# First full version of a hand-synchronised, software-pipelined gated cross-attention plus top-2 MoE block over batch pairs

A Trainium2 kernel in raw Bass, reviewed for correctness before it was run.

## The reference

~~~python
import numpy as np
import jax
import jax.numpy as jnp
def _softmax(x, axis=-1):
    return jax.nn.softmax(x, axis=axis)
def _gelu(x):
    return jax.nn.gelu(x, approximate=True)
def _silu(x):
    return jax.nn.silu(x)
def _sigmoid(x):
    return jax.nn.sigmoid(x)
def _layernorm(x, axis=-1, eps=1e-05):
    m = jnp.mean(x, axis=axis, keepdims=True)
    v = jnp.var(x, axis=axis, keepdims=True)
    return (x - m) / jnp.sqrt(v + eps)
def _scatter_add(tgt, idx, src, axis=0):
    return tgt.at[idx].add(src)
def _segment_sum(src, seg, n):
    return jax.ops.segment_sum(src, seg, n)
kernel_name = 'mk_flamingo_gated_d1_seqx_r8_f5b7fb'
def setup_inputs(seed: int=0):
    np.random.seed(seed)
    _w = jnp.asarray
    def _rec_inputs():
        import jax
        import jax.numpy as jnp
        _rk = jax.random.key(seed)
        x = -0.0002928 + 1 * jax.random.normal(jax.random.fold_in(_rk, 1), (32, 64, 256), jnp.float32)
        _lenS = 64 - jax.random.randint(jax.random.fold_in(_rk, 7), (32,), 0, max(1, 64 // 4) + 1, jnp.int32)
        _lenS2 = 64 - jax.random.randint(jax.random.fold_in(_rk, 8), (32,), 0, max(1, 64 // 4) + 1, jnp.int32)
        _ctx_2048P = jax.random.normal(jax.random.fold_in(_rk, 11), (32, 16, 256), jnp.float32)
        _ctx_2048c = jax.random.dirichlet(jax.random.fold_in(_rk, 511), 0.3 * jnp.ones((16,), jnp.float32), (32, 64))
        _ctx_2048t = jnp.einsum('bsk,bkd->bsd', _ctx_2048c, _ctx_2048P)
        _ctx_2048t = _ctx_2048t * jax.lax.rsqrt(jnp.mean(jnp.square(_ctx_2048t)) + 1e-12) * 0.953939
        ctx_2048 = -1.39393e-06 + 0.999914 * (_ctx_2048t + 0.3 * jax.random.normal(jax.random.fold_in(_rk, 611), (32, 64, 256), jnp.float32))
        _g = jax.random.normal(jax.random.fold_in(_rk, 9001), (2, 1), jnp.float32)
        _g = jnp.sign(_g) * jnp.maximum(jnp.abs(_g), 1.0) + (_g == 0) * 1.0
        g_xattn = _g[0]
        g_ffn = _g[1]
        return (x, ctx_2048, g_xattn, g_ffn)
    x, ctx_2048, g_xattn, g_ffn = _rec_inputs()
    def _L0_xattn_setup():
        import math
        import jax, jax.numpy as jnp
        import numpy as np
        N_HEADS = 8
        CHANNELS = 64
        K_CH = CHANNELS // N_HEADS
        THETA = 10000.0
        def _rope_freqs(length, dim):
            inv_freq = 1.0 / THETA ** (jnp.arange(0, dim, 2, dtype=jnp.float32) / dim)
            f = jnp.arange(length, dtype=jnp.float32)[:, None] * inv_freq[None, :]
            return jnp.concatenate([f, f], axis=-1)
        def _apply_rotary(pos, t):
            half = t.shape[-1] // 2
            rot = jnp.concatenate([-t[..., half:], t[..., :half]], axis=-1)
            return t * jnp.cos(pos) + rot * jnp.sin(pos)
        def _proj(inp, W, b):
            return jnp.einsum('oc,bct->bot', W, inp) + b[None, :, None]
        key = jax.random.key(seed)
        ks = jax.random.split(key, 10)
        B, C, T = (4, CHANNELS, 256)
        bound = math.sqrt(6.0 / (C + C))
        def w(k):
            return jax.random.uniform(k, (C, C), jnp.float32, -bound, bound)
        return {'x': jax.random.normal(ks[0], (B, C, T), jnp.float32), 'c': jax.random.normal(ks[1], (B, C, T), jnp.float32), 'Wq': w(ks[2]), 'bq': jnp.zeros((C,), jnp.float32), 'Wk': w(ks[3]), 'bk': jnp.zeros((C,), jnp.float32), 'Wv': w(ks[4]), 'bv': jnp.zeros((C,), jnp.float32), 'Wo': w(ks[5]), 'bo': jnp.zeros((C,), jnp.float32)}
    _L0_xattn_all = _L0_xattn_setup()
    _L0_xattn_in = {k: v for k, v in _L0_xattn_all.items() if k in ('Wq', 'bq', 'Wk', 'bk', 'Wv', 'bv', 'Wo', 'bo')}
    del _L0_xattn_all
    def _L0_ffn_setup():
        import jax, jax.numpy as jnp
        import numpy as np
        TOP_K = 2
        key = jax.random.key(seed)
        ks = jax.random.split(key, 5)
        B, T, D, E, H = (4, 256, 256, 8, 176)
        s = 1.0 / np.sqrt(D)
        sh = 1.0 / np.sqrt(H)
        return {'x': jax.random.normal(ks[0], (B, T, D), dtype=jnp.float32), 'Wg': jax.random.normal(ks[1], (E, D), dtype=jnp.float32) * s, 'W1': jax.random.normal(ks[2], (E, H, D), dtype=jnp.float32) * s, 'W2': jax.random.normal(ks[3], (E, H, D), dtype=jnp.float32) * s, 'W3': jax.random.normal(ks[4], (E, D, H), dtype=jnp.float32) * sh}
    _L0_ffn_all = _L0_ffn_setup()
    _L0_ffn_in = {k: v for k, v in _L0_ffn_all.items() if k in ('Wg', 'W1', 'W2', 'W3')}
    del _L0_ffn_all
    return {'x': x, 'ctx_2048': ctx_2048, 'g_xattn': g_xattn, 'g_ffn': g_ffn, 'L0_xattn_Wq': _L0_xattn_in['Wq'], 'L0_xattn_bq': _L0_xattn_in['bq'], 'L0_xattn_Wk': _L0_xattn_in['Wk'], 'L0_xattn_bk': _L0_xattn_in['bk'], 'L0_xattn_Wv': _L0_xattn_in['Wv'], 'L0_xattn_bv': _L0_xattn_in['bv'], 'L0_xattn_Wo': _L0_xattn_in['Wo'], 'L0_xattn_bo': _L0_xattn_in['bo'], 'L0_ffn_Wg': _L0_ffn_in['Wg'], 'L0_ffn_W1': _L0_ffn_in['W1'], 'L0_ffn_W2': _L0_ffn_in['W2'], 'L0_ffn_W3': _L0_ffn_in['W3']}
def reference(x, ctx_2048, g_xattn, g_ffn, L0_xattn_Wq, L0_xattn_bq, L0_xattn_Wk, L0_xattn_bk, L0_xattn_Wv, L0_xattn_bv, L0_xattn_Wo, L0_xattn_bo, L0_ffn_Wg, L0_ffn_W1, L0_ffn_W2, L0_ffn_W3):
    import jax
    import jax.numpy as jnp
    def _L0_xattn_ref(x, c, Wq, bq, Wk, bk, Wv, bv, Wo, bo):
        import math
        import jax, jax.numpy as jnp
        import numpy as np
        N_HEADS = 8
        CHANNELS = 64
        K_CH = CHANNELS // N_HEADS
        THETA = 10000.0
        def _rope_freqs(length, dim):
            inv_freq = 1.0 / THETA ** (jnp.arange(0, dim, 2, dtype=jnp.float32) / dim)
            f = jnp.arange(length, dtype=jnp.float32)[:, None] * inv_freq[None, :]
            return jnp.concatenate([f, f], axis=-1)
        def _apply_rotary(pos, t):
            half = t.shape[-1] // 2
            rot = jnp.concatenate([-t[..., half:], t[..., :half]], axis=-1)
            return t * jnp.cos(pos) + rot * jnp.sin(pos)
        def _proj(inp, W, b):
            return jnp.einsum('oc,bct->bot', W, inp) + b[None, :, None]
        b, _, t_t = x.shape
        t_s = c.shape[2]
        q_emb = _rope_freqs(t_t, K_CH)
        k_emb = _rope_freqs(t_s, K_CH)
        def split_heads(t):
            return t.reshape(b, N_HEADS, K_CH, t.shape[2]).transpose(0, 1, 3, 2)
        q = split_heads(_proj(x, Wq, bq))
        k = split_heads(_proj(c, Wk, bk))
        v = split_heads(_proj(c, Wv, bv))
        q = _apply_rotary(q_emb, q)
        k = _apply_rotary(k_emb, k)
        scores = jnp.einsum('bhtc,bhsc->bhts', q, k) / math.sqrt(K_CH)
        p_attn = jax.nn.softmax(scores, axis=-1)
        out = jnp.einsum('bhts,bhsc->bhtc', p_attn, v)
        out = out.transpose(0, 1, 3, 2).reshape(b, N_HEADS * K_CH, t_t)
        return _proj(out, Wo, bo)
    def _L0_ffn_ref(x, Wg, W1, W2, W3):
        import jax, jax.numpy as jnp
        import numpy as np
        TOP_K = 2
        E = Wg.shape[0]
        scores = jnp.einsum('btd,ed->bte', x, Wg)
        topk_s, topk_i = jax.lax.top_k(scores, TOP_K)
        probs = jax.nn.softmax(topk_s, axis=-1)
        onehot = (topk_i[..., None] == jnp.arange(E)).astype(x.dtype)
        w = jnp.einsum('btk,btke->bte', probs, onehot)
        y = jnp.zeros_like(x)
        for e in range(E):
            h = jax.nn.silu(jnp.einsum('btd,hd->bth', x, W1[e])) * jnp.einsum('btd,hd->bth', x, W2[e])
            y = y + w[..., e:e + 1] * jnp.einsum('bth,dh->btd', h, W3[e])
        return y
    x = x + jnp.tanh(g_xattn[0]) * _L0_xattn_ref(_layernorm(x, axis=-1), ctx_2048, L0_xattn_Wq, L0_xattn_bq, L0_xattn_Wk, L0_xattn_bk, L0_xattn_Wv, L0_xattn_bv, L0_xattn_Wo, L0_xattn_bo)
    x = x + jnp.tanh(g_ffn[0]) * _L0_ffn_ref(_layernorm(x, axis=-1), L0_ffn_Wg, L0_ffn_W1, L0_ffn_W2, L0_ffn_W3)
    return x
_drawn_inputs = setup_inputs
def setup_inputs(seed=0):
    import zlib
    import numpy as np
    out = dict(_drawn_inputs(seed))
    spreads = {'L0_xattn_bq': (0.0, 0.1),
     'L0_xattn_bk': (0.0, 0.1),
     'L0_xattn_bv': (0.0, 0.1),
     'L0_xattn_bo': (0.0, 0.1)}
    factors = {}
    for name, (base, spread) in spreads.items():
        noise = np.random.default_rng([zlib.crc32(name.encode()), seed]).standard_normal(out[name].shape)
        drawn = base * np.exp(spread * noise) if base else spread * noise
        out[name] = jnp.asarray(drawn.astype(out[name].dtype))
    for name, factor in factors.items():
        out[name] = (out[name] * factor).astype(out[name].dtype)
    return out
~~~

## The kernel

A first version; none has passed the check yet.

The kernel computes the whole gated block (layernorm, rotary cross-attention, residual, layernorm, top-2 mixture of experts, residual) for 32 batches, taken two at a time on 128 partitions. Scores run as float32r matmuls on high/low split operands. The row maximum is folded into the transposed score matmul through two extra contraction rows, so the exponential needs no separate subtraction. Attention for one pair overlaps the expert phase of the two pairs before it. Each engine has its own instruction stream with explicit semaphores, and a dynamic loop covers the steady state between unrolled ends.

~~~python
from contextlib import ExitStack
import numpy as np
import concourse.bass as bass
from concourse import mybir
F32 = mybir.dt.float32
F32R = mybir.dt.float32r
U32 = mybir.dt.uint32
ALU = mybir.AluOpType
ACT = mybir.ActivationFunctionType
AX = mybir.AxisListType
B, C, T = 32, 64, 256
HEADS, KCH = 8, 8
E, HID = 8, 176
P = 128
PAIRS = B // 2
GH = 4
GPP = 2 * HEADS // GH
GROUPS = PAIRS * GPP
TC = T // P
SCALE = float(KCH) ** -0.5
EPS = 1e-5
FCH = E * HID // P
UP = 2 * HID
ROUTES = 9
MROW = 3 * KCH
C_COS, C_SIN, C_SEL, C_ID, C_ONE, C_IOTA = 0, T, 2 * T, 2 * T + 16 * P, 2 * T + 17 * P, 2 * T + 17 * P + 1
C_ALL = C_IOTA + E
def constants():
    inv = np.float32(1.0) / np.power(np.float32(10000.0), np.arange(0, KCH, 2, dtype=np.float32) / np.float32(KCH))
    f = np.arange(T, dtype=np.float32)[:, None] * inv.astype(np.float32)[None, :]
    f = np.concatenate([f, f], axis=-1)
    sign = np.where(np.arange(KCH) < KCH // 2, -1.0, 1.0).astype(np.float32)
    out = np.zeros((P, C_ALL), np.float32)
    out[:, C_COS:C_COS + T] = np.tile(np.cos(f).T, (P // KCH, 1))
    out[:, C_SIN:C_SIN + T] = np.tile((np.sin(f) * sign).T, (P // KCH, 1))
    rows = ((0, 1), (2,), (0, 2), (1,))
    sel = np.zeros((P, 4, GPP, P), np.float32)
    for kind in range(4):
        for g in range(GPP):
            for j in range(GH):
                for r in rows[kind]:
                    for c in range(KCH):
                        sel[g * GH * KCH + j * KCH + c, kind, g, 32 * j + r * KCH + c] = 1.0
    out[:, C_SEL:C_SEL + 16 * P] = sel.reshape(P, 16 * P)
    out[:, C_ID:C_ID + P] = np.eye(P, dtype=np.float32)
    for j in range(GH):
        out[32 * j + MROW:32 * j + MROW + 2, C_ONE] = 1.0
    out[:, C_IOTA:C_IOTA + E] = np.arange(E, dtype=np.float32)
    return out
class Pair:
    def __init__(self, v, least=None):
        self.v, self.least, self.known = v, least, least is None
    def __add__(self, n):
        return Pair(self.v + n, None if self.known else self.least + n)
    def __sub__(self, n):
        return Pair(self.v - n, None if self.known else self.least - n)
def build(nc, x, ctx_in, w_proj, w_o, vecs, bv, gates, w_up, w_down, const, out):
    x_d = x.rearrange("(n b) c t -> n (b c) t", b=2)
    c_d = ctx_in.rearrange("(n b) c t -> n (b c) t", b=2)
    o_d = out.rearrange("(n b) c t -> n (b c) t", b=2)
    with ExitStack() as stack:
        def sb(name, shape, dt=F32):
            return stack.enter_context(nc.sbuf_tensor(name, shape, dt))
        def bank(name):
            return stack.enter_context(nc.psum_tensor(name, [P, 512], F32))
        def sem(name):
            return stack.enter_context(nc.semaphore(name))
        cst = sb("cst", [P, C_ALL])
        cosT, sinT = cst[:, C_COS:C_COS + T], cst[:, C_SIN:C_SIN + T]
        ident = cst[:, C_ID:C_ID + P]
        m_rows_one = cst[:, C_ONE:C_ONE + 1]
        iota8 = cst[:, C_IOTA:C_IOTA + E]
        sel_r = sb("sel_r", [P, 4, GPP, P], F32R)
        ident_r = sb("ident_r", [P, P], F32R)
        wp = sb("wp", [P, 5, P])
        wo = sb("wo", [P, 2, C])
        vec = sb("vec", [P, 5])
        bvb = sb("bvb", [P, TC, 2 * HEADS, KCH])
        gts = sb("gts", [P, 2])
        tg = sb("tg", [P, 2])
        tgo = sb("tgo", [P, 1])
        tgh = sb("tgh", [P, 1])
        wup = sb("wup", [P, 2, E + E * UP])
        wdn = sb("wdn", [P, FCH, T])
        xt = sb("xt", [P, 2, T])
        ct = sb("ct", [P, 2, T])
        stats = sb("stats", [P, 6])
        mv = sb("mv", [P, 2])
        rstd = sb("rstd", [P, 1])
        xn = sb("xn", [P, T])
        rot_a = sb("rot_a", [P, 2, T])
        rot_b = sb("rot_b", [P, 2, T])
        roped = sb("roped", [P, 2, T])
        qk_hi = sb("qk_hi", [P, 2, 2, T], F32R)
        qk_lo = sb("qk_lo", [P, 2, 2, T], F32R)
        vE = sb("vE", [P, 2, TC, 2 * HEADS, 32])
        xres = sb("xres", [P, 2, T])
        qS = sb("qS", [P, 2, T], F32R)
        qM = sb("qM", [P, 2, T], F32R)
        kM = sb("kM", [P, 2, GH, T], F32R)
        negm = sb("negm", [P, GH, TC])
        mpl = sb("mpl", [P, TC, P], F32R)
        probs = sb("probs", [P, 2, GH, TC, T])
        powers = sb("powers", [P, 2])
        veps, veps2 = sb("veps", [P, 1]), sb("veps2", [P, 1])
        den, rden = sb("den", [P, T]), sb("rden", [P, T])
        att = sb("att", [P, GPP, T])
        x1 = sb("x1", [P, 2, T])
        stats2 = sb("stats2", [P, 6])
        mv2 = sb("mv2", [P, 2])
        rstd2 = sb("rstd2", [P, 1])
        xn2 = sb("xn2", [P, T])
        xT2 = sb("xT2", [P, 2, P])
        sc8 = sb("sc8", [P, E])
        top8 = sb("top8", [P, 8])
        idx8 = sb("idx8", [P, 8], U32)
        idxf = sb("idxf", [P, 2])
        rt = sb("rt", [P, 8])
        oh = sb("oh", [P, 2, E])
        wts = sb("wts", [P, E])
        th = sb("th", [P, 2, HID])
        ug = sb("ug", [P, 2, HID])
        hid = sb("hid", [P, E * HID])
        hT = sb("hT", [P, FCH, P])
        s_bank = [bank("s_bank0"), bank("s_bank1")]
        st_bank = [bank("st_bank0"), bank("st_bank1")]
        pv_bank = bank("pv_bank")
        up_bank = [bank("up_bank0"), bank("up_bank1")]
        misc = bank("misc")
        w_in = sem("w_in")
        x_in = [sem("x_in0"), sem("x_in1")]
        stored = [sem("stored0"), sem("stored1")]
        zeroed = sem("zeroed")
        tanh_g = sem("tanh_g")
        gates_ready = sem("gates_ready")
        consts_r = sem("consts_r")
        q_proj, k_proj, v_proj = sem("q_proj"), sem("k_proj"), sem("v_proj")
        stacked, scored, scoredT = sem("stacked"), sem("scored"), sem("scoredT")
        m_turned, pv_done, o_done = sem("m_turned"), sem("pv_done"), sem("o_done")
        x2_turned, up_done, h_turned, y_done = sem("x2_turned"), sem("up_done"), sem("h_turned"), sem("y_done")
        stack_copied, exp_done = sem("stack_copied"), sem("exp_done")
        x2_copied, sc_copied, tanh_done = sem("x2_copied"), sem("sc_copied"), sem("tanh_done")
        h_copied, dexp_done = sem("h_copied"), sem("dexp_done")
        ln1, ln2 = sem("ln1"), sem("ln2")
        q_roped, k_roped, v_copied = sem("q_roped"), sem("k_roped"), sem("v_copied")
        reduced, m_split, m_added = sem("reduced"), sem("m_split"), sem("m_added")
        den_spread, inverted, normed, x1_done = sem("den_spread"), sem("inverted"), sem("normed"), sem("x1_done")
        top2, u_done, h_done, y_added = sem("top2"), sem("u_done"), sem("h_done"), sem("y_added")
        root1, root2, pool_consts = sem("root1"), sem("root2"), sem("pool_consts")
        q_split, k_split, xres_done, routed = sem("q_split"), sem("k_split"), sem("xres_done"), sem("routed")
        W_DMAS = 2 * 2 + HEADS + 7
        LOOP_FROM = 2
        LOOP_TO = PAIRS - 2
        def wait(eng, s, p, per, plus):
            if p.known:
                if per * p.v + plus > 0:
                    eng.wait_ge(s, per * p.v + plus)
            else:
                assert per * p.least + plus > 0, (s, per, plus, p.least)
                eng.wait_ge(s, p.v * per + plus if plus else p.v * per)
        def settled(eng):
            eng.wait_ge(zeroed, 1)
        def bodies(eng, body):
            body(Pair(0), 0)
            body(Pair(1), 1)
            with eng.Fori(LOOP_FROM // 2, LOOP_TO // 2) as i:
                body(Pair(i * 2, LOOP_FROM), 0)
                body(Pair(i * 2 + 1, LOOP_FROM + 1), 1)
            for p in range(LOOP_TO, PAIRS + 2):
                body(Pair(p), p % 2)
        def at(p, low, high):
            if p.known:
                return low <= p.v <= high
            assert low <= LOOP_FROM and high >= LOOP_TO - 1
            return True
        def scores_here(p):
            return at(p, 0, PAIRS - 1)
        def before_here(p, g):
            return at(p, 0 if g else 1, PAIRS if g == 0 else PAIRS - 1)
        def norm_here(p, g):
            return at(p, 0 if g > 1 else 1, PAIRS if g < 2 else PAIRS - 1)
        def next_here(p):
            return at(p, 0, PAIRS - 2)
        def prev_here(p):
            return at(p, 1, PAIRS)
        def prev2_here(p):
            return at(p, 2, PAIRS + 1)
        def wait_input(eng, p, par):
            wait(eng, x_in[par], p, 16, 32 - 16 * par)
        def wait_stored(eng, p, par):
            wait(eng, stored[par], p, 8, 16 - 8 * par)
        block = stack.enter_context(nc.Block())
        @block.sync
        def _(sp):
            def load(p, par):
                wait(sp, xres_done, p, 1, -1)
                wait(sp, ln1, p, 3, -3)
                wait(sp, v_proj, p, 1, -1)
                settled(sp)
                sp.dma_start(xt[:, par, :], x_d[p.v, :, :]).then_inc(x_in[par], 16)
                sp.dma_start(ct[:, par, :], c_d[p.v, :, :]).then_inc(x_in[par], 16)
            load(Pair(0), 0)
            sp.wait_ge(zeroed, 1)
            for b in range(2):
                sp.dma_start(wp[b * C:(b + 1) * C, :, b * C:(b + 1) * C],
                             w_proj.rearrange("c (n o) -> c n o", n=5)).then_inc(w_in, 16)
            sp.dma_start(vec[:], vecs).then_inc(w_in, 16)
            sp.dma_start(cst[:], const).then_inc(w_in, 16)
            load(Pair(1), 1)
            sp.dma_start(gts[:], gates.to_broadcast([P, 2])).then_inc(w_in, 16)
            sp.dma_start(bvb[:].rearrange("p s h c -> p (s h c)"), bv.to_broadcast([P, TC * 2 * C])).then_inc(w_in, 16)
            for h in range(HEADS):
                g, j = divmod(h, GH)
                sp.dma_start(wo[32 * j:32 * j + KCH, g, :], w_o[h * KCH:(h + 1) * KCH, :]).then_inc(w_in, 16)
            sp.dma_start(wup[:], w_up.rearrange("(k p) n -> p k n", p=P)).then_inc(w_in, 16)
            sp.dma_start(wdn[:], w_down.rearrange("(k p) n -> p k n", p=P)).then_inc(w_in, 16)
            def body(p, par):
                if prev2_here(p):
                    wait(sp, y_added, p, 1, -1)
                    settled(sp)
                    sp.dma_start(o_d[(p - 2).v, :, :], x1[:, par, :]).then_inc(stored[par], 16)
                if at(p, 0, PAIRS - 3):
                    if prev2_here(p):
                        wait_stored(sp, p - 2, par)
                    load(p + 2, par)
            bodies(sp, body)
            sp.wait_ge(stored[0], 16 * (PAIRS // 2))
            sp.wait_ge(stored[1], 16 * (PAIRS // 2))
        @block.tensor
        def _(pe):
            def score(p, g, h):
                G4 = 4 * g + h
                par = g % 2
                if h == 0:
                    wait(pe, stack_copied, p, 4, g + 1)
                wait(pe, reduced, p, 16, G4 - 1)
                for t in range(TC):
                    mm = pe.matmul(s_bank[h % 2][:, t * T:(t + 1) * T], qS[:, par, t * P:(t + 1) * P],
                                   kM[:, par, h, :], start=True, stop=True)
                mm.then_inc(scored, 1)
            def score_t(p, g, h):
                n = 4 * (g - 1) + h
                par = (g - 1) % 2
                if h == 0:
                    wait(pe, m_added, p, 4, g)
                wait(pe, exp_done, p, 16, n - 1)
                for s in range(TC):
                    mm = pe.matmul(st_bank[h % 2][:, s * T:(s + 1) * T], kM[:, par, h, s * P:(s + 1) * P],
                                   qM[:, par, :], start=True, stop=True)
                mm.then_inc(scoredT, 1)
            def weigh(p, g):
                par = (g - 1) % 2
                vpar = PARITY[0] if g else 1 - PARITY[0]
                gg = (g - 1) % GPP
                wait(pe, exp_done, p, 16, 4 * g)
                wait(pe, m_added, p, 4, g + 1) if scores_here(p) else None
                wait(pe, normed, p, 4, g - 2)
                for s in range(TC):
                    for j in range(GH):
                        mm = pe.matmul(pv_bank[32 * j:32 * j + 32, (gg % 2) * T:(gg % 2) * T + T],
                                       vE[:, vpar, s, gg * GH + j, :], probs[:, par, j, s, :],
                                       start=(s == 0), stop=(s == TC - 1))
                mm.then_inc(pv_done, 1)
            def turn_m(p, g):
                wait(pe, m_split, p, 8, 2 * g + 2)
                wait(pe, normed, p, 4, g - 1)
                for t in range(TC):
                    mm = pe.matmul(pv_bank[:, (g % 2) * T + t * P:(g % 2) * T + (t + 1) * P], mpl[:, t, :],
                                   ident_r[:], start=True, stop=True)
                mm.then_inc(m_turned, 1)
            def stack_qk(p, g, par):
                if g == 0:
                    wait(pe, q_split, p, 3, 3)
                    wait(pe, k_split, p, 3, 3)
                for n in range(2):
                    for part, src in enumerate((qk_hi, qk_lo)):
                        mm = pe.matmul(misc[:, n * T:(n + 1) * T], sel_r[:, 2 * n + part, g, :], src[:, par, n, :],
                                       start=(part == 0), stop=(part == 1))
                mm.then_inc(stacked, 1)
            def project(p, par, n):
                src = xn[:] if n == 0 else ct[:, par, :]
                if n == 0:
                    wait(pe, ln1, p, 3, 3)
                else:
                    wait_input(pe, p, par)
                for r in range(2):
                    mm = pe.matmul(misc[:, r * T:(r + 1) * T], wp[:, 2 * n + r, :], src, start=True, stop=True)
                mm.then_inc(q_proj if n == 0 else k_proj, 1)
            def project_v(p, par):
                for s in range(TC):
                    mm = pe.matmul(misc[:, s * P:(s + 1) * P], ct[:, par, s * P:(s + 1) * P], wp[:, 4, :],
                                   start=True, stop=True)
                mm.then_inc(v_proj, 1)
            def project_o(p):
                wait(pe, normed, p, 4, 4)
                for g in range(2):
                    for b in range(2):
                        mm = pe.matmul(misc[b * C:(b + 1) * C, 0:T], wo[:, g, :], att[:, 2 * b + g, :],
                                       start=(g == 0), stop=(g == 1))
                mm.then_inc(o_done, 1)
            def turn_x2(p):
                wait(pe, ln2, p, 3, 3)
                wait(pe, y_added, p, 1, 0)
                for k in range(2):
                    mm = pe.transpose(up_bank[1][:, k * P:(k + 1) * P], xn2[:, k * P:(k + 1) * P], ident)
                mm.then_inc(x2_turned, 1)
            def up(p, e):
                if e == 0:
                    wait(pe, x2_copied, p, 1, 1)
                wait(pe, h_done, p, 8, e - 1)
                cols = (0, E + UP) if e == 0 else (E + e * UP, E + (e + 1) * UP)
                at_ = 0 if e == 0 else E
                for k in range(2):
                    mm = pe.matmul(up_bank[e % 2][:, at_:E + UP], xT2[:, k, :], wup[:, k, cols[0]:cols[1]],
                                   start=(k == 0), stop=(k == 1))
                mm.then_inc(up_done, 1)
            def turn_h(p, r):
                if r == 0:
                    wait(pe, h_done, p, 8, 8)
                else:
                    wait(pe, h_copied, p, 3, r)
                for k in range(4 * r, min(4 * r + 4, FCH)):
                    mm = pe.transpose(up_bank[1][:, (k % 4) * P:(k % 4 + 1) * P], hid[:, k * P:(k + 1) * P], ident)
                mm.then_inc(h_turned, 1)
            def down(p):
                wait(pe, h_copied, p, 3, 3)
                for k in range(FCH):
                    mm = pe.matmul(up_bank[1][:, 0:T], hT[:, k, :], wdn[:, k, :], start=(k == 0), stop=(k == FCH - 1))
                mm.then_inc(y_done, 1)
            PARITY = [0]
            def body(p, par):
                PARITY[0] = par
                for g in range(GPP):
                    for h in range(GH):
                        if scores_here(p):
                            score(p, g, h)
                        if before_here(p, g):
                            score_t(p, g, h)
                        if prev2_here(p):
                            if g == 0 and h < 3:
                                up(p - 2, 5 + h)
                            if g == 1 and h < 3:
                                turn_h(p - 2, h)
                        if prev_here(p):
                            if g == 1 and h == 2:
                                if scores_here(p):
                                    wait(pe, stack_copied, p, 4, 2)
                                if next_here(p):
                                    wait(pe, q_roped, p, 1, 2)
                                project_o(p - 1)
                            if g == 2 and h == 0:
                                turn_x2(p - 1)
                            if g == 2 and h > 1:
                                up(p - 1, h - 2)
                            if g == 3 and h < 3:
                                up(p - 1, 2 + h)
                        if prev2_here(p) and g == 1 and h == 3:
                            down(p - 2)
                    if scores_here(p):
                        if g == 0:
                            wait(pe, stack_copied, p, 4, 1)
                            stack_qk(p, 1, par)
                        elif g == 1:
                            if prev_here(p):
                                wait(pe, x1_done, p, 1, 0)
                            elif next_here(p):
                                wait(pe, q_roped, p, 1, 2)
                            stack_qk(p, 2, par)
                        elif g == 2:
                            wait(pe, k_roped, p, 1, 2) if next_here(p) else wait(pe, stack_copied, p, 4, 3)
                            stack_qk(p, 3, par)
                        elif next_here(p):
                            wait(pe, v_copied, p, 1, 2)
                            stack_qk(p + 1, 0, 1 - par)
                        turn_m(p, g)
                    if next_here(p) and g < 3:
                        wait(pe, stack_copied, p, 4, g + 2)
                        if g < 2:
                            project(p + 1, 1 - par, g)
                        else:
                            project_v(p + 1, 1 - par)
                    if before_here(p, g):
                        weigh(p, g)
            pe.wait_ge(w_in, 16 * W_DMAS)
            pe.wait_ge(zeroed, 1)
            project(Pair(0), 0, 0)
            pe.wait_ge(q_roped, 1)
            project(Pair(0), 0, 1)
            pe.wait_ge(k_roped, 1)
            project_v(0, 0)
            pe.wait_ge(v_copied, 1)
            pe.wait_ge(consts_r, 1)
            stack_qk(Pair(0), 0, 0)
            bodies(pe, body)
        @block.scalar
        def _(act):
            def expo(p, g, h):
                n = 4 * (g - 1) + h
                wait(act, scoredT, p, 16, n + 1)
                wait(act, pv_done, p, 4, g - 2)
                nc.scalar.activation(probs[:, (g - 1) % 2, h, :, :].rearrange("p s t -> p (s t)"), st_bank[h % 2][:],
                                     ACT.Exp, scale=SCALE).then_inc(exp_done, 1)
            def copy_stack(p, g):
                par = g % 2
                wait(act, stacked, p, 4, g + 1)
                wait(act, scoredT, p, 16, 4 * (g - 1))
                wait(act, m_added, p, 4, g - 1)
                nc.scalar.activation(qS[:, par, :], misc[:, 0:T], ACT.Identity)
                for j in range(GH):
                    rows = slice(32 * j, 32 * j + 32)
                    last = nc.scalar.activation(kM[rows, par, j, :], misc[rows, T:2 * T], ACT.Identity,
                                                bias=m_rows_one[rows, :])
                last.then_inc(stack_copied, 1)
            def tanh(p, e):
                wait(act, up_done, p, 8, e + 1)
                wait(act, u_done, p, 8, e - 1)
                nc.scalar.activation(th[:, e % 2, :], up_bank[e % 2][:, E:E + HID], ACT.Tanh,
                                     scale=0.5).then_inc(tanh_done, 1)
            def body(p, par):
                for g in range(GPP):
                    for h in range(GH):
                        if before_here(p, g):
                            expo(p, g, h)
                        if prev2_here(p):
                            if g == 0 and h < 3:
                                tanh(p - 2, 5 + h)
                            if g == 1 and h < 3:
                                wait(act, h_turned, p - 2, 3, h + 1)
                                n = min(4, FCH - 4 * h) * P
                                nc.scalar.activation(hT[:, 4 * h:4 * h + n // P, :].rearrange("p k t -> p (k t)"),
                                                     up_bank[1][:, 0:n], ACT.Identity).then_inc(h_copied, 1)
                        if prev_here(p):
                            if g == 2 and h == 0:
                                wait(act, x2_turned, p, 1, 0)
                                wait(act, up_done, p, 8, -8)
                                nc.scalar.activation(xT2[:].rearrange("p k t -> p (k t)"), up_bank[1][:, 0:2 * P],
                                                     ACT.Identity).then_inc(x2_copied, 1)
                            if g == 2 and h == 2:
                                wait(act, up_done, p, 8, -7)
                                wait(act, top2, p, 2, -2)
                                nc.scalar.activation(sc8[:], up_bank[0][:, 0:E], ACT.Identity).then_inc(sc_copied, 1)
                            if g == 2 and h > 1:
                                tanh(p - 1, h - 2)
                            if g == 3 and h < 3:
                                tanh(p - 1, 2 + h)
                    if scores_here(p):
                        if g < 3:
                            copy_stack(p, g + 1)
                        elif next_here(p):
                            copy_stack(p + 1, 0)
                    if prev_here(p) and g == 2:
                        wait(act, routed, p, ROUTES, -ROUTES + 1)
                        nc.scalar.activation(rt[:, 1:2], rt[:, 0:1], ACT.Exp).then_inc(dexp_done, 1)
            act.wait_ge(w_in, 16 * W_DMAS)
            nc.scalar.activation(tg[:], gts[:], ACT.Tanh).then_inc(tanh_g, 1)
            act.wait_ge(zeroed, 2)
            copy_stack(Pair(0), 0)
            bodies(act, body)
        @block.vector
        def _(dve):
            def ln_step(s, rooted, k, p, src, mid, agg, inv, dst):
                if k == 0:
                    nc.vector.bn_stats(mid[:], src).then_inc(s, 1)
                elif k == 1:
                    wait(dve, s, p, 3, 1)
                    settled(dve)
                    nc.vector.bn_aggr(agg[:], mid[:]).then_inc(s, 1)
                else:
                    wait(dve, rooted, p, 2, 2)
                    nc.vector.tensor_scalar(dst[:], src, agg[:, 0:1], inv[:, 0:1], ALU.subtract,
                                            ALU.mult).then_inc(s, 1)
            def norm_x(p, par, k):
                if k == 0:
                    wait_input(dve, p, par)
                if k == 2:
                    wait(dve, q_proj, p, 1, 0)
                ln_step(ln1, root1, k, p, xt[:, par, :], stats, mv, rstd, xn)
            def norm_x1(p, par, k):
                if k == 0:
                    wait(dve, x1_done, p, 1, 1)
                if k == 2:
                    wait(dve, x2_turned, p, 1, 0)
                ln_step(ln2, root2, k, p, x1[:, par, :], stats2, mv2, rstd2, xn2)
            def rope(p, n):
                wait(dve, q_proj if n == 0 else k_proj, p, 1, 1)
                wait(dve, q_split if n == 0 else k_split, p, 3, -2)
                nc.vector.scalar_tensor_tensor(rot_a[:, n, :], misc[:, 0:T], vec[:, 2 * n:2 * n + 1], cosT,
                                               ALU.add, ALU.mult)
                nc.vector.scalar_tensor_tensor(rot_b[:, n, :], misc[:, T:2 * T], vec[:, 2 * n + 1:2 * n + 2], sinT,
                                               ALU.add, ALU.mult).then_inc(q_roped if n == 0 else k_roped, 1)
            def copy_v(p, par):
                wait(dve, v_proj, p, 1, 1)
                wait(dve, pv_done, p, 4, -4)
                nc.vector.tensor_tensor(vE[:, par, :, :, 0:KCH],
                                        misc[:, 0:T].rearrange("p (s h c) -> p s h c", s=TC, c=KCH), bvb[:],
                                        ALU.add).then_inc(v_copied, 1)
            def row_max(p, g, h):
                wait(dve, scored, p, 16, 4 * g + h + 1)
                nc.vector.tensor_reduce(negm[:, h, :], s_bank[h % 2][:].rearrange("p (t s) -> p t s", t=TC), AX.X,
                                        ALU.max, negate=True).then_inc(reduced, 1)
            def split_m(p, g, k):
                if k == 0:
                    wait(dve, reduced, p, 16, 4 * g + 4)
                    wait(dve, m_turned, p, 4, g)
                else:
                    wait(dve, m_split, p, 8, 2 * g + 1)
                hi = mpl[:, :, MROW::32]
                lo = mpl[:, :, MROW + 1::32]
                src = negm[:].rearrange("p h t -> p t h")
                if k == 0:
                    nc.vector.tensor_copy(hi, src).then_inc(m_split, 1)
                else:
                    nc.vector.tensor_tensor(lo, src, hi.bitcast(F32), ALU.subtract).then_inc(m_split, 1)
            def add_m(p, g):
                wait(dve, m_turned, p, 4, g + 1)
                wait(dve, scoredT, p, 16, 4 * (g - 1))
                nc.vector.tensor_tensor(qM[:, g % 2, :], pv_bank[:, (g % 2) * T:(g % 2) * T + T],
                                        qS[:, g % 2, :].bitcast(F32), ALU.add).then_inc(m_added, 1)
            SPREAD = [KCH] * 32
            def normalise(p, g, k):
                half = (g % 2) * T
                o = pv_bank[:, half:half + T]
                if k == 0:
                    wait(dve, pv_done, p, 4, g - 1)
                    settled(dve)
                    nc.vector.stream_shuffle(den[:], o, SPREAD).then_inc(den_spread, 1)
                elif k == 1:
                    wait(dve, den_spread, p, 4, g - 1)
                    nc.vector.reciprocal(rden[:], den[:]).then_inc(inverted, 1)
                else:
                    wait(dve, inverted, p, 4, g - 1)
                    wait(dve, o_done, p, 1, -1)
                    nc.vector.tensor_tensor(att[:, (g - 2) % GPP, :], o, rden[:], ALU.mult).then_inc(normed, 1)
            def glu_a(p, e):
                wait(dve, tanh_done, p, 8, e + 1)
                nc.vector.scalar_tensor_tensor(ug[:, e % 2, :], th[:, e % 2, :], 1.0, up_bank[e % 2][:, E:E + HID],
                                               ALU.add, ALU.mult).then_inc(u_done, 1)
            def glu_b(p, e):
                wait(dve, u_done, p, 8, e + 1)
                if e == 0:
                    wait(dve, routed, p, ROUTES, ROUTES)
                    wait(dve, h_turned, p, 3, 0)
                nc.vector.scalar_tensor_tensor(hid[:, e * HID:(e + 1) * HID], ug[:, e % 2, :], wts[:, e:e + 1],
                                               up_bank[e % 2][:, E + HID:E + UP], ALU.mult,
                                               ALU.mult).then_inc(h_done, 1)
            def body(p, par):
                for g in range(GPP):
                    for h in range(GH):
                        if scores_here(p):
                            row_max(p, g, h)
                        if norm_here(p, g) and h < 3:
                            normalise(p, g, h)
                        if g == 0 and next_here(p) and h != 2:
                            norm_x(p + 1, 1 - par, min(h, 2))
                        if prev2_here(p):
                            if g == 0:
                                if h < 3 :
                                    if h == 0:
                                        glu_b(p - 2, 4)
                                if h > 0:
                                    glu_a(p - 2, 4 + h)
                                    glu_b(p - 2, 4 + h)
                            if g == 2 and h == 0:
                                wait(dve, y_done, p, 1, -1)
                                nc.vector.tensor_tensor(x1[:, par, :], up_bank[1][:, 0:T], x1[:, par, :],
                                                        ALU.add).then_inc(y_added, 1)
                        if prev_here(p):
                            if g == 1 and h == 2:
                                wait(dve, o_done, p, 1, 0)
                                wait(dve, xres_done, p, 1, 0)
                                if p.known and p.v >= 3:
                                    wait_stored(dve, p - 3, 1 - par)
                                nc.vector.scalar_tensor_tensor(x1[:, 1 - par, :], misc[:, 0:T], tg[:, 0:1],
                                                               xres[:, 1 - par, :], ALU.mult,
                                                               ALU.add).then_inc(x1_done, 1)
                            if g == 2 and h == 3:
                                glu_a(p - 1, 0)
                            if g == 3:
                                glu_b(p - 1, h)
                                glu_a(p - 1, h + 1)
                    if scores_here(p):
                        split_m(p, g, 0)
                    if g == 1 and prev_here(p):
                        norm_x1(p - 1, 1 - par, 0)
                    if scores_here(p):
                        split_m(p, g, 1)
                    if g == 1 and prev_here(p):
                        norm_x1(p - 1, 1 - par, 1)
                    if g == 2 and prev_here(p):
                        wait(dve, sc_copied, p, 1, 0)
                        wait(dve, routed, p, ROUTES, -ROUTES)
                        settled(dve)
                        nc.vector.max(top8[:], sc8[:]).then_inc(top2, 1)
                    if scores_here(p):
                        add_m(p, g)
                    if g == 2 and prev_here(p):
                        wait(dve, top2, p, 2, -1)
                        settled(dve)
                        nc.vector.max_index(idx8[:], top8[:], sc8[:]).then_inc(top2, 1)
                        glu_a(p - 1, 1)
                    if next_here(p):
                        if g < 2:
                            rope(p + 1, g)
                        elif g == 2:
                            copy_v(p + 1, 1 - par)
                    if g == 1 and prev_here(p):
                        norm_x1(p - 1, 1 - par, 2)
            nc.vector.memset(wp[:], 0.0)
            nc.vector.memset(wo[:], 0.0).then_inc(zeroed, 1)
            nc.vector.memset(mpl[:].bitcast(F32), 0.0)
            nc.vector.memset(vE[:], 1.0)
            nc.vector.memset(kM[:].bitcast(F32), 0.0).then_inc(zeroed, 1)
            dve.wait_ge(w_in, 16 * W_DMAS)
            for k in range(3):
                norm_x(Pair(0), 0, k)
            nc.vector.tensor_copy(sel_r[:], cst[:, C_SEL:C_SEL + 16 * P].rearrange("p (a b c) -> p a b c", a=4, b=GPP))
            nc.vector.tensor_copy(ident_r[:], ident).then_inc(consts_r, 1)
            dve.wait_ge(tanh_g, 1)
            nc.vector.tensor_scalar(tgo[:], vec[:, 4:5], tg[:, 0:1], None, ALU.mult)
            nc.vector.tensor_scalar(tgh[:], tg[:, 1:2], 0.5, None, ALU.mult).then_inc(gates_ready, 1)
            dve.wait_ge(zeroed, 2)
            rope(Pair(0), 0)
            rope(Pair(0), 1)
            copy_v(Pair(0), 0)
            bodies(dve, body)
        @block.gpsimd
        def _(pool):
            def split_qk(p, par, n):
                s = q_split if n == 0 else k_split
                wait(pool, q_roped if n == 0 else k_roped, p, 1, 1)
                nc.gpsimd.tensor_tensor(roped[:, n, :], rot_a[:, n, :], rot_b[:, n, :], ALU.add).then_inc(s, 1)
                wait(pool, s, p, 3, 1)
                wait(pool, stacked, p, 4, -4)
                settled(pool)
                nc.gpsimd.tensor_copy(qk_hi[:, par, n, :], roped[:, n, :]).then_inc(s, 1)
                wait(pool, s, p, 3, 2)
                nc.gpsimd.tensor_tensor(qk_lo[:, par, n, :], roped[:, n, :], qk_hi[:, par, n, :].bitcast(F32),
                                        ALU.subtract).then_inc(s, 1)
            def residual(p, par):
                wait_input(pool, p, par)
                wait(pool, x1_done, p, 1, -1)
                settled(pool)
                nc.gpsimd.tensor_scalar(xres[:, par, :], xt[:, par, :], tgo[:, 0:1], None,
                                        ALU.add).then_inc(xres_done, 1)
            def inverse_root(p, s, done, agg, shifted, inv):
                wait(pool, s, p, 3, 2)
                settled(pool)
                nc.gpsimd.tensor_scalar(shifted[:], agg[:, 1:2], EPS, None, ALU.add).then_inc(done, 1)
                wait(pool, done, p, 2, 1)
                nc.gpsimd.tensor_tensor(inv[:], shifted[:], powers[:, 0:1], ALU.pow).then_inc(done, 1)
            def root_x(p):
                inverse_root(p, ln1, root1, mv, veps, rstd)
            def root_x1(p):
                inverse_root(p, ln2, root2, mv2, veps2, rstd2)
            def route(p):
                def step(k):
                    wait(pool, routed, p, ROUTES, k)
                wait(pool, top2, p, 2, 2)
                nc.gpsimd.tensor_tensor(rt[:, 0:1], top8[:, 1:2], top8[:, 0:1], ALU.subtract).then_inc(routed, 1)
                settled(pool)
                nc.gpsimd.tensor_copy(idxf[:], idx8[:, 0:2]).then_inc(routed, 1)
                wait(pool, dexp_done, p, 1, 1)
                settled(pool)
                nc.gpsimd.tensor_scalar(rt[:, 5:6], rt[:, 1:2], 1.0, None, ALU.add).then_inc(routed, 1)
                step(3)
                nc.gpsimd.tensor_tensor(rt[:, 2:3], rt[:, 5:6], powers[:, 1:2], ALU.pow).then_inc(routed, 1)
                step(4)
                nc.gpsimd.tensor_tensor(rt[:, 3:4], tgh[:], rt[:, 2:3], ALU.mult).then_inc(routed, 1)
                step(5)
                nc.gpsimd.tensor_tensor(rt[:, 4:5], rt[:, 3:4], rt[:, 1:2], ALU.mult).then_inc(routed, 1)
                settled(pool)
                nc.gpsimd.tensor_scalar(oh[:, 0, :], iota8, idxf[:, 0:1], rt[:, 3:4], ALU.is_equal,
                                        ALU.mult).then_inc(routed, 1)
                step(6)
                settled(pool)
                nc.gpsimd.tensor_scalar(oh[:, 1, :], iota8, idxf[:, 1:2], rt[:, 4:5], ALU.is_equal,
                                        ALU.mult).then_inc(routed, 1)
                step(8)
                wait(pool, h_done, p, 8, 0)
                nc.gpsimd.tensor_tensor(wts[:], oh[:, 0, :], oh[:, 1, :], ALU.add).then_inc(routed, 1)
            def body(p, par):
                if next_here(p):
                    root_x(p + 1)
                    split_qk(p + 1, 1 - par, 0)
                if prev_here(p):
                    root_x1(p - 1)
                if next_here(p):
                    split_qk(p + 1, 1 - par, 1)
                if prev_here(p):
                    route(p - 1)
                if next_here(p):
                    residual(p + 1, 1 - par)
            nc.gpsimd.memset(powers[:, 0:1], -0.5)
            nc.gpsimd.memset(powers[:, 1:2], -1.0).then_inc(pool_consts, 1)
            pool.wait_ge(pool_consts, 1)
            root_x(Pair(0))
            pool.wait_ge(gates_ready, 1)
            split_qk(Pair(0), 0, 0)
            split_qk(Pair(0), 0, 1)
            residual(Pair(0), 0)
            bodies(pool, body)
_OUTS = [((B, C, T), "float32")]
def kernel(**inputs):
    import numpy as _np
    import concourse.bacc as _bacc
    from concourse import mybir as _mybir
    from concourse.bass_utils import run_bass_kernel_spmd as _run
    a = {k: _np.asarray(v) for k, v in inputs.items()}
    turn = _np.arange(C).reshape(HEADS, 2, KCH // 2)[:, ::-1, :].reshape(C)
    wq, wk, wv = (a["L0_xattn_W" + n] for n in "qkv")
    bq, bk, bo = (a["L0_xattn_b" + n] for n in "qko")
    w_proj = _np.concatenate([wq.T, wq[turn].T, wk.T, wk[turn].T, wv.T], axis=1)
    vecs = _np.stack([_np.concatenate([v, v]) for v in (bq, bq[turn], bk, bk[turn], bo)], axis=1)
    bv = _np.concatenate([a["L0_xattn_bv"]] * (2 * TC))[None, :]
    gates = _np.concatenate([a["g_xattn"], a["g_ffn"]])[None, :]
    up = _np.concatenate([a["L0_ffn_W1"], a["L0_ffn_W2"]], axis=1).reshape(E * UP, T)
    w_up = _np.concatenate([a["L0_ffn_Wg"], up], axis=0).T
    w_down = a["L0_ffn_W3"].transpose(0, 2, 1).reshape(E * HID, T)
    given = {"x": a["x"], "ctx": a["ctx_2048"], "w_proj": w_proj, "w_o": a["L0_xattn_Wo"].T, "vecs": vecs, "bv": bv,
             "gates": gates, "w_up": w_up, "w_down": w_down, "const": constants()}
    nc = _bacc.Bacc("TRN2", target_bir_lowering=False, num_devices=1)
    arrays, args = {}, []
    for name, v in given.items():
        v = _np.ascontiguousarray(v)
        arrays[f"in_{name}_dram"] = v
        args.append(nc.dram_tensor(f"in_{name}_dram", v.shape, _mybir.dt.from_np(v.dtype), kind="ExternalInput").ap())
    for i, (shape, dtype) in enumerate(_OUTS):
        dt = _mybir.dt.from_np(_np.dtype(dtype))
        args.append(nc.dram_tensor(f"out_{i}_dram", shape, dt, kind="ExternalOutput").ap())
    build(nc, *args)
    r = _run(nc, [arrays], core_ids=[0])
    return r.results[0]["out_0_dram"]
~~~

## The check

The check is the build for the chip, then a run in the instruction-level simulator with its race detector on. The run must end, and the outputs must be finite and agree with the reference within bounds. The ways it can end:

A. it passes
B. a data race: two accesses to the same memory (SBUF, PSUM or DRAM) that nothing orders, a PSUM bank conflict among them
C. a semaphore race: a wait that different increments can meet, or an increment or clear that is not ordered with a wait and can change what the wait sees
D. deadlock or hang: instructions wait on each other for ever, whether the build finds the cycle, the simulator stops, or the run times out
E. NaN or inf turns up in an output or on the way
F. wrong values: finite, but they differ from the reference by more than the check allows
G. a read of memory that was never written or still holds another tile's data, or an access out of bounds
H. the build refuses the kernel: no space, an operand or instruction that the hardware rules do not allow, or a check of the builder such as low-precision accumulation
I. the chip stops the program with an error

## The review, before the run

**Start-up loads: least trusted.** PE, ACT and DVE all wait for the weights, with `pe.wait_ge(w_in, 16 * W_DMAS)` and its twins on `act` and `dve`. The constant is `W_DMAS = 2 * 2 + HEADS + 7`. With `HEADS` = 8 that is 19, so the threshold is 304.

The transfers that carry `.then_inc(w_in, 16)` on the sync engine are:
- `wp`: 2, from `for b in range(2)`
- `vec` and `cst`: 2
- `gts` and `bvb`: 2
- `wo`: 8, one per head
- `wup` and `wdn`: 2

That is 16 transfers, so `w_in` stops at 256. The two `load` calls mixed in between increment `x_in[par]`, and nothing else touches `w_in`. The threshold is 48 higher than the semaphore can reach, which is three transfers too many.

What every engine does then:
- **PE** stops before `project(Pair(0), 0, 0)`.
- **ACT** stops before the gate tanh, so `tanh_g` stays 0.
- **DVE** finishes its five memsets (`zeroed` = 2) and stops before `norm_x(Pair(0), 0, 0)`, so `ln1` stays 0.
- **Pool** sets `powers`, then waits in `root_x(Pair(0))` for `ln1` >= 2.
- **SP** issues all start-up loads, enters body 0 and reaches `load(p + 2, par)`. That waits for `xres_done` >= 1, which only Pool can raise.

No engine can move, and no output is stored.

**Before that point.** The DMAs into `wp` and `wo` follow `sp.wait_ge(zeroed, 1)`. That increment sits on the second DVE memset, after the `wp` memset in the same in-order queue. The eight `wo` slices and two `wp` blocks are disjoint. The first two `load` calls write opposite halves of `xt` and `ct`. No compute engine reads loaded data, so no race, NaN or unwritten read should come earlier.

**Builder assertions in `wait`.** The dynamic loop has p from 2 to 13, with least values 2 and 3. The tightest cases still give positive thresholds:
- `y_added` with p-1 gives 1.
- `h_done` 8(p-2)+e-1 gives 4 for e = 5.
- `u_done` 8(p-2)+e-1 gives 4 for e = 5.
- `x2_turned` on p-1 gives 1.

`at` also accepts every range used there.

**Space.** Eight PSUM tensors of [128, 512] fp32 fill exactly the eight 2 KiB banks that the Trainium skill's PSUM page gives. SBUF comes to roughly 140 KB per partition, well inside the usable size. About 55 semaphores are used, out of the 256 on the core, of which some are reserved.

**Shapes.**
- `bvb` has 2·16·8 = 256 elements and `bv` has 4·64 = 256.
- `wup` is 2·2824 columns from 256 rows, and `wdn` is 11·128 = 1408 rows.
- `mpl[:, :, MROW::32]` selects columns 24, 56, 88 and 120, which matches four heads.
- The widest matmul output is 360 columns.

**Reuse of inputs.** `load(p + 2)` waits for `xres_done` >= p+1, `ln1` >= 3(p+1) and `v_proj` >= p+1. All readers of pair p are done, so the next pair's increments on `x_in[par]` cannot satisfy an older wait.

**Numerics.** The selector rows form hi·hi + hi·lo + lo·hi. The ones in rows 24 and 25 of each 32-row strip add the split negative maximum. The scheme looks sound but is never reached.

**Remaining doubt on the build.** A build refusal would come before the simulator. The candidates are `ALU.pow` in a Pool `tensor_tensor`, float32r operands first zeroed through a `bitcast(F32)` memset, and register-valued waits inside `Fori`. Nothing in the code shows that any of these is refused.

The repair for the proven fault is to set `W_DMAS` to 16, or to count it from the transfers as they are issued.

Chances: A 1%, B 3%, C 1%, D 84%, E 1%, F 1%, G 1%, H 7%, I 1%.

Forecast: D.

## The result

The version deadlocked.

~~~text
DeadlockException: Deadlock detected!
simulate(): machine quiescent with 6 timeline(s) still parked — deadlock:
  core 0 I-176: parked on SemWait { wait: SyncWait { sync_type: semaphore, id: 100, ant_name: Some("w_in"), wait_mode: sem_ge_imm, wait_value: Some(304), wait_reg: None }, receive_overhead_ns: 12 }
  core 0 I-1937: parked on SemWait { wait: SyncWait { sync_type: semaphore, id: 100, ant_name: Some("w_in"), wait_mode: sem_ge_imm, wait_value: Some(304), wait_reg: None }, receive_overhead_ns: 8 }
  core 0 I-1939: parked on DeviceAcquire { device: Engine { engine: Activation, component: WAIT_STAGE }, role: OTHER, parts: DeviceParts { mask: 65535, mode: 0 } }
  core 0 I-2848: parked on SemWait { wait: SyncWait { sync_type: semaphore, id: 100, ant_name: Some("w_in"), wait_mode: sem_ge_imm, wait_value: Some(304), wait_reg: None }, receive_overhead_ns: 11 }
  core 0 I-4103: parked on SemWait { wait: SyncWait { sync_type: semaphore, id: 129, ant_name: Some("ln1"), wait_mode: sem_ge_imm, wait_value: Some(2), wait_reg: None }, receive_overhead_ns: 8 }
  core 0 I-77: parked on SemWait { wait: SyncWait { sync_type: semaphore, id: 150, ant_name: Some("xres_done"), wait_mode: sem_ge_imm, wait_value: Some(1), wait_reg: None }, receive_overhead_ns: 0 }
  The program has branches, so an instruction said to be still to come may never run.
  Core 0: PE is stuck at I-176 (EventSemaphore, just before kernel.py:287): w_in (Sem100) is 256 and must be >= 304. Everything found on this core that adds to it has run; SP I-74 (DMACopy, kernel.py:216) is the last in program order.
  Core 0: DVE is stuck at I-2848 (EventSemaphore, just before kernel.py:463): w_in (Sem100) is 256 and must be >= 304. Everything found on this core that adds to it has run; SP I-74 (DMACopy, kernel.py:216) is the last in program order.
  Core 0: ACT is stuck at I-1937 (Activation, kernel.py:455): w_in (Sem100) is 256 and must be >= 304. Everything found on this core that adds to it has run; SP I-74 (DMACopy, kernel.py:216) is the last in program order.
  Core 0: PL is stuck at I-4103 (EventSemaphore, just before kernel.py:648): ln1 (Sem129) is 0 and must be >= 2. DVE I-2849 (BNStats, kernel.py:463) would add 1, but comes 1 instruction after I-2848, where DVE is stuck; 17 more instructions would add to it.
  Core 0: SP is stuck at I-77 (EventSemaphore, just before kernel.py:200): xres_done (Sem150) is 0 and must be >= 1. PL I-4124 (TensorScalarPtr, kernel.py:643) would add 1, but comes 13 instructions after I-4103, where PL is stuck; 5 more instructions would add to it.
~~~

## The repair

A later version passed the same check. Against the failing version:

~~~diff
--- before.py
+++ after.py
@@ -131,6 +131,7 @@
         x_in = [sem("x_in0"), sem("x_in1")]
         stored = [sem("stored0"), sem("stored1")]
         zeroed = sem("zeroed")
+        waits_over = sem("waits_over")
         tanh_g = sem("tanh_g")
         gates_ready = sem("gates_ready")
         consts_r = sem("consts_r")
@@ -148,9 +149,10 @@
         top2, u_done, h_done, y_added = sem("top2"), sem("u_done"), sem("h_done"), sem("y_added")
         root1, root2, pool_consts = sem("root1"), sem("root2"), sem("pool_consts")
         q_split, k_split, xres_done, routed = sem("q_split"), sem("k_split"), sem("xres_done"), sem("routed")
-        W_DMAS = 2 * 2 + HEADS + 7
+        W_DMAS = 2 + HEADS + 6
         LOOP_FROM = 2
         LOOP_TO = PAIRS - 2
+        LOADER = [None]
         def wait(eng, s, p, per, plus):
             if p.known:
                 if per * p.v + plus > 0:
@@ -158,8 +160,10 @@
             else:
                 assert per * p.least + plus > 0, (s, per, plus, p.least)
                 eng.wait_ge(s, p.v * per + plus if plus else p.v * per)
+                if eng is LOADER[0]:
+                    settled(eng)
         def settled(eng):
-            eng.wait_ge(zeroed, 1)
+            eng.sem_inc(waits_over, 1)
         def bodies(eng, body):
             body(Pair(0), 0)
             body(Pair(1), 1)
@@ -192,11 +196,11 @@
         block = stack.enter_context(nc.Block())
         @block.sync
         def _(sp):
+            LOADER[0] = sp
             def load(p, par):
                 wait(sp, xres_done, p, 1, -1)
                 wait(sp, ln1, p, 3, -3)
                 wait(sp, v_proj, p, 1, -1)
-                settled(sp)
                 sp.dma_start(xt[:, par, :], x_d[p.v, :, :]).then_inc(x_in[par], 16)
                 sp.dma_start(ct[:, par, :], c_d[p.v, :, :]).then_inc(x_in[par], 16)
             load(Pair(0), 0)
@@ -217,7 +221,6 @@
             def body(p, par):
                 if prev2_here(p):
                     wait(sp, y_added, p, 1, -1)
-                    settled(sp)
                     sp.dma_start(o_d[(p - 2).v, :, :], x1[:, par, :]).then_inc(stored[par], 16)
                 if at(p, 0, PAIRS - 3):
                     if prev2_here(p):
@@ -253,8 +256,10 @@
                 vpar = PARITY[0] if g else 1 - PARITY[0]
                 gg = (g - 1) % GPP
                 wait(pe, exp_done, p, 16, 4 * g)
-                wait(pe, m_added, p, 4, g + 1) if scores_here(p) else None
-                wait(pe, normed, p, 4, g - 2)
+                if scores_here(p):
+                    wait(pe, m_added, p, 4, g + 1)
+                else:
+                    wait(pe, normed, p, 4, g - 1)
                 for s in range(TC):
                     for j in range(GH):
                         mm = pe.matmul(pv_bank[32 * j:32 * j + 32, (gg % 2) * T:(gg % 2) * T + T],
@@ -577,7 +582,8 @@
                                 glu_a(p - 1, 0)
                             if g == 3:
                                 glu_b(p - 1, h)
-                                glu_a(p - 1, h + 1)
+                                if h:
+                                    glu_a(p - 1, h + 1)
                     if scores_here(p):
                         split_m(p, g, 0)
                     if g == 1 and prev_here(p):
~~~

## Which parts matter

Each of these was run through the same check:

- the repair without its part at lines 161 to 195 (from `def settled(eng):`) of the failing version: passed the check
- the repair without its part at lines 199 to 199 (from `settled(sp)`) of the failing version: passed the check
- the repair without its part at lines 220 to 220 (from `settled(sp)`) of the failing version: passed the check
- only the part of the repair at lines 151 to 154 (from `W_DMAS = 2 * 2 + HEADS + 7`) of the failing version: failed with a data race ("RaceCondition: Single-core race (core 0) / WRITE(ug) without proper synchronization with prior op WRITE(ug) which is DVE instruction #104, but this WRITE is only synchronized with DVE instructions through #103. / Prior Instruction I-3066 : DVE TensorScalarPtr wait:S[tanh_done]>=2 out=[dt.float32@ug_set+176:[[352, 128], [1, 176]]] in=[dt.float32@th_set+176:[[352, 128], [1, 176]], 1, dt.float32@up_bank1_set+8:[[512, 128], [1, 176]]] op0=AluOpType.add reverse0=False op1=AluOpType.mult reverse1=False apply_transpose=False is_tensor_scalar_addr=False is_scala")
- the repair without its part at lines 256 to 580 (from `wait(pe, m_added, p, 4, g + 1) if scores_here(p) else None`) of the failing version: failed with a data race ("RaceCondition: Single-core race (core 0) / WRITE(ug) without proper synchronization with prior op WRITE(ug) which is DVE instruction #104, but this WRITE is only synchronized with DVE instructions through #103. / Prior Instruction I-3064 : DVE TensorScalarPtr wait:S[tanh_done]>=2 out=[dt.float32@ug_set+176:[[352, 128], [1, 176]]] in=[dt.float32@th_set+176:[[352, 128], [1, 176]], 1, dt.float32@up_bank1_set+8:[[512, 128], [1, 176]]] op0=AluOpType.add reverse0=False op1=AluOpType.mult reverse1=False apply_transpose=False is_tensor_scalar_addr=False is_scala")
- only the part of the repair at lines 134 to 134 (from `tanh_g = sem("tanh_g")`) of the failing version: deadlocked, as before

## Why

**The fault.** The line `W_DMAS = 2 * 2 + HEADS + 7` gives 4 + 8 + 7 = 19. The three waits on `w_in` for `16 * W_DMAS` therefore ask for 304.

On the sync engine, 16 transfers carry `.then_inc(w_in, 16)`: two for `wp`, one each for `vec`, `cst`, `gts` and `bvb`, eight for `wo`, and one each for `wup` and `wdn`. That makes 256. The `load` calls between them raise `x_in[par]` instead. The tool prints the same figures: `w_in (Sem100) is 256 and must be >= 304`, and everything found on the core that adds to it has run.

**The chain.** This is not a cycle. It is a chain that ends at a count nobody can supply.
- In SP's code all 16 increments come first (SP I-74 is the last). SP then waits at I-77 in `load(p + 2, par)` of the first body for `xres_done` >= 1.
- The first Pool instruction that would raise `xres_done` (I-4124) comes 13 instructions after I-4103, where Pool waits for `ln1` >= 2 in `root_x(Pair(0))`.
- The first DVE instruction that would raise `ln1` (I-2849) comes one instruction after I-2848, where DVE waits for `w_in`.
- PE (I-176) and ACT (I-1937) wait for `w_in` directly. I-1939 is parked on the Activation engine's wait stage.

**What removes it.** `W_DMAS = 2 + HEADS + 6` is 16, so the threshold is 256. That part alone ends the deadlock, so it is a cure. The run then fails with a data race on `ug`, which the deadlock had hidden.

**The second fault.** The DVE body issues `glu_a(p - 1, 1)` after `max_index` at g == 2. At g == 3, h == 0 it issues `glu_a(p - 1, h + 1)`, which is again expert 1. Both write `ug[:, 1, :]`. The prior write in the message, at `ug_set+176` with `wait:S[tanh_done]>=2`, fits expert 1 of the first pair. The next write to that half in the code is the duplicate. The only `u_done` wait between the two is `glu_b` of expert 0, for `u_done` >= 1, which the expert-0 write already supplies.

With the duplicate, `u_done` also rises nine times a pair, while its waits assume eight. The second pair's first `glu_b` wait, for 9, could be met by the first pair alone. `if h:` removes the duplicate and restores eight.

**Which parts matter.** The repair without its part at lines 256 to 580 fails with the same race, so that part is needed. It holds both `if h:` and the new waits in `weigh`, and no run separates them. By reading, the `weigh` change strengthens a wait only at p = 16, g = 0. At the other steps it drops a `normed` wait, and PE's own `turn_m` for the same p and g, issued just before, already asks for one more. There the old code waited for `normed` >= 62 and the new code waits for 63, so that DVE has finished with the other half of `pv_bank` before PE writes to the bank. Whether the check needs that is not settled.

The change at lines 161 to 195, which covers `settled`, and the two removed `settled(sp)` calls were each left out singly, and the check passed. None of them is needed on its own. Declaring `waits_over` alone deadlocks as before. The `W_DMAS` line together with the part at lines 256 to 580 and nothing else is not run.

## On a chip

Yes for the deadlock: by the code, `w_in` can only reach 256, so three engines would wait for ever, and the Trainium skill's page on debugging hangs lists unsatisfiable semaphore waits among the usual causes of a hang. What the duplicate write to `ug` would do to the results on a chip is not shown.

## The review in hindsight

The review was right in letter and cause. The deciding step was to list every transfer that carries `.then_inc(w_in, 16)`, reach 256, and set that against `W_DMAS` times 16. Its account of where each engine stops matches the tool's report, including SP's wait for `xres_done` >= 1.

The runs show one gap. It checked `u_done` only as one of "The tightest cases still give positive thresholds". It did not count how often the body raises that semaphore per pair. The count would have shown nine calls of `glu_a` against a stride of eight: expert 0 at g == 2, expert 1 after `max_index`, experts 1 to 4 at g == 3, and 5 to 7 in the next body.

Its proposed repair, "set `W_DMAS` to 16", was offered for the proven fault only. The run of that change alone ended in the race on `ug`. The gap does not touch the forecast, because the deadlock comes before that code runs.

## What to carry to other kernels

Where a wait is a constant that sums transfers issued elsewhere, list the instructions that raise that semaphore and add them up. A threshold even a little above the total stops every engine behind it. A deadlock at start-up hides everything after it, so also count each loop semaphore's increments per trip against the stride its waits assume. A positive threshold says nothing about that count. In a software-pipelined body, check that a step moved earlier was also taken out of its old place.
